# A change to a kernel

A Trainium2 kernel in raw Bass. Each change is traced through the code before it is run; then its result is given, and at the end why.

## The inputs

From the reference program:

~~~python
kernel_name = 'mk_conv_seq_d4_conv_nchw256_r4_f172ab'
~~~

The reference program's inputs, by name, type and shape:

~~~text
x: float32 [8, 64, 16, 16]
L0_conv_Wq: float32 [8, 64]
L0_conv_bq: float32 [8]
L0_conv_Wk: float32 [8, 64]
L0_conv_bk: float32 [8]
L0_conv_Wv: float32 [32, 64]
L0_conv_bv: float32 [32]
L0_conv_Wo: float32 [64, 32]
L0_conv_bo: float32 [64]
L0_conv_gamma: float32 [1]
L1_conv_Wq: float32 [8, 64]
L1_conv_bq: float32 [8]
L1_conv_Wk: float32 [8, 64]
L1_conv_bk: float32 [8]
L1_conv_Wv: float32 [64, 64]
L1_conv_bv: float32 [64]
L2_conv_gamma0: float32 [64]
L2_conv_beta0: float32 [64]
L2_conv_w0: float32 [64, 64, 3, 3]
L2_conv_gamma1: float32 [64]
L2_conv_beta1: float32 [64]
L2_conv_w1: float32 [64, 64, 3, 3]
L3_conv_weight: float32 [4, 4, 16]
L3_conv_bias: float32 [4, 16]
~~~

## The kernel

This version passes the check below. Parts that the changes do not touch are left out, as marked.

~~~python
from contextlib import ExitStack
import concourse.bass as bass
import numpy as np
from concourse import mybir
F32 = mybir.dt.float32
F16 = mybir.dt.float16
BF16 = mybir.dt.bfloat16
U32 = mybir.dt.uint32
ALU = mybir.AluOpType
ACT = mybir.ActivationFunctionType
AX = mybir.AxisListType
P = 128
B, C, H, W = 8, 64, 16, 16
G = 2
PAIRS = B // G
N = H * W
CH = N // P
FREE = PAIRS * N
LAYERS = 2
ITERS = LAYERS * PAIRS
CQ = C // 8
CV = C // 2
PARTS = ((0, 0), (0, 1), (1, 0), (1, 1), (0, 2), (2, 0), (1, 2), (2, 1))
SPLIT = 3
BLOCK = 32
PART_ROWS = (0, 64, 96)
TAPS = 9
WP = W + 2
HALF = 512
Q = 4
CJ = C // Q
NTOT = B * N
BN_EPS = 1e-5
M2 = 2
WARM = (4, 13, 2, 14, 3, 15)
WARM_START = (6, 1, 2)
WARM_ATTENTION = (1, 1, 4, 2)
E_SQUARE_MIN = 1e-37
FP16_ROOM = 128.0
(P_BQK0, P_BQK1, P_GAMMA, P_BO, P_BV0, P_BV1, P_BNG0, P_BNB0, P_BNG1, P_BNB1,
 P_BIAS3) = range(11)
P_W3 = 11
P_COLS = P_W3 + Q * Q
K_ID = 0
K_MH = K_ID + P
K_FIRST = K_MH + 1
K_AVG = K_FIRST
K_DIF = K_AVG + P
K_REP = K_DIF + P
K_ONES = K_REP + P
K_MASKJ = K_ONES + P
K_HOT = K_MASKJ + C
K_EXPO = K_HOT + Q
K_EPSN = K_EXPO + Q
K_OWN = K_EPSN + C
K_COLS = K_OWN + G * P
A_P0, A_V0, A_O0, A_P1, A_V1 = (P * n for n in range(5))
A_COLS = 5 * P
def constants():
    part = np.arange(P)
    same_c = part[:, None] % C == part[None, :] % C
    same_g = part[:, None] // C == part[None, :] // C
    k = np.zeros((P, K_COLS), np.float32)
    k[:, K_ID:K_ID + P] = np.eye(P)
    k[:, K_AVG:K_AVG + P] = 0.5 * same_c
    k[:, K_DIF:K_DIF + P] = np.where(same_c, np.where(same_g, 0.5, -0.5), 0)
    k[:, K_REP:K_REP + P] = (part[:, None] % CJ == part[None, :] % CJ) / NTOT
    k[:, K_ONES:K_ONES + P] = 1.0 / (P * C * TAPS)
    k[:, K_MASKJ:K_MASKJ + C] = part[:, None] % CJ == part[None, :C] % CJ
    k[:, K_HOT:K_HOT + Q] = (part[:, None] % C) // CJ == np.arange(Q)
    k[:, K_EXPO] = -0.5
    k[:, K_EXPO + 1:K_EXPO + Q] = -0.5 * k[:, K_HOT + 1:K_HOT + Q]
    k[:C, K_EPSN:K_EPSN + C] = BN_EPS * NTOT * np.eye(C)
    k[:, K_MH] = -0.5
    for g in range(G):
        k[:, K_OWN + g * P:K_OWN + (g + 1) * P] = same_c * (part[:, None] // C == g)
    return k
def selectors():
    out = np.zeros((P, 3, P), np.float16)
    out[:, 0] = np.eye(P)
    for g in range(G):
        for n, pair in enumerate(PARTS):
            for o in range(2):
                for ch in range(CQ):
                    row = PART_ROWS[pair[o]] + (o * G + g) * CQ + ch
                    out[row, 1 + o, g * C + n * CQ + ch] = 1.0
    return out
def build(nc, x, attn_w, params, consts, select, conv_w, out):
    with ExitStack() as ctx:
        def sb(name, shape, dt=F32):
            return ctx.enter_context(nc.sbuf_tensor(name, shape, dt))
        def sem(name):
            return ctx.enter_context(nc.semaphore(name))
# ... lines 94 to 96 left out
        kst = sb("kst", [P, K_COLS])
        half = sb("half", [P, 3, P], F16)
# ... lines 99 to 103 left out
        qk = sb("qk", [P, ITERS, 2, N], BF16)
        vt = sb("vt", [P, 2, CH, P])
        negmax = sb("negmax", [P, 2, G * CH])
        total = sb("total", [P, 2, G * CH])
        lntot = sb("lntot", [P, 2, G * CH])
        shift = sb("shift", [P, 2, CH, P])
        shift_t = sb("shift_t", [P, 2, N], BF16)
        ones16 = sb("ones16", [P, P], BF16)
        probs = sb("probs", [P, 2, G, CH, N])
        stats = [sb(f"stats{n}", [P, 6 * k]) for n, k in ((0, PAIRS), (1, PAIRS), (2, 1))]
        mv = [sb(f"mv{n}", [P, 2]) for n in range(3)]
        npre = sb("npre", [P, 1])
        nxm = sb("nxm", [P, 1])
        nscale = sb("nscale", [P, 1])
        rstd = [sb(f"rstd{n}", [P, 1]) for n in range(2)]
        bn_s = [sb(f"bn_s{n}", [P, 1]) for n in range(2)]
        bn_b = [sb(f"bn_b{n}", [P, 1]) for n in range(2)]
        bn_t = [sb(f"bn_t{n}", [P, 8]) for n in range(2)]
        sign = [sb(f"sign{n}", [P, TAPS, C]) for n in range(2)]
        taps = [sb(f"taps{n}", [P, TAPS, C], BF16) for n in range(2)]
        wabs = [sb(f"wabs{n}", [P, 1]) for n in range(2)]
        esq, einv, eps1 = (sb(name, [P, 1]) for name in ("esq", "einv", "eps1"))
        emean = sb("emean", [P, 2])
        z0 = [sb(f"z0{n}", [P, N]) for n in range(2)]
        act32 = sb("act32", [P, FREE])
        base = sb("base", [P, N])
        conv_in = [[sb(f"conv_in{n}{g}", [P, PAIRS, H + 2, WP], F16) for g in range(G)] for n in range(2)]
# ... lines 131 to 135 left out
        cov_q = sb("cov_q", [P, Q, Q])
# ... lines 137 to 154 left out
        banks = [ctx.enter_context(nc.psum_tensor(f"bank{n}", [P, HALF], F32)) for n in range(8)]
# ... lines 156 to 158 left out
        pb_conv = [[banks[n] for n in ns] for ns in ((0, 1, 4, 5), (6, 7, 2, 0))]
        pb_small = banks[3]
        pb_e = banks[5]
        pb_yt = banks[4:6]
        pb_gram = banks[1]
        pb_out = pb_conv[1]
        pb_warm = banks[6]
        pb_q = banks[0]
        pb_mean = banks[7]
        R_COL = 8
        pb_bias = banks[4]
        pb_means = banks[2]
        x_in = [sem(f"x_in{n}") for n in range(PAIRS)]
        p0_in, vo0_in, aw1_in = sem("p0_in"), sem("vo0_in"), sem("aw1_in")
        prm_in, id_in, half_in, kst_in = sem("prm_in"), sem("id_in"), sem("half_in"), sem("kst_in")
        cw_in = [sem(f"cw_in{n}") for n in range(2)]
        pads_set = sem("pads_set")
        wv0_mm, wv0_set, const0_set = sem("wv0_mm"), sem("wv0_set"), sem("const0_set")
        gbo_set = sem("gbo_set")
# ... lines 178 to 184 left out
        rows_mm, rows_out = sem("rows_mm"), sem("rows_out")
        shift_set, ones16_set = sem("shift_set"), sem("ones16_set")
        pow2_out = sem("pow2_out")
        t_mm, exp_out = sem("t_mm"), sem("exp_out")
        pv_mm, x_out = sem("pv_mm"), sem("x_out")
        dve_step, w3_set = sem("dve_step"), sem("w3_set")
        sign_out, taps_out = sem("sign_out"), sem("taps_out")
        wabs_out, e_mm = sem("wabs_out"), sem("e_mm")
        bn_v, pivot_set = sem("bn_v"), sem("pivot_set")
        comb_mm = sem("comb_mm")
        stats0_raw, stats0_out, eps1_set = sem("stats0_raw"), sem("stats0_out"), sem("eps1_set")
        var_out, rstd_out = sem("var_out"), sem("rstd_out")
        scale_out, shift0_set = sem("scale_out"), sem("shift0_set")
        shift_part, eps_set = sem("shift_part"), sem("eps_set")
        act_out, hi0_out, hi1_out = sem("act_out"), sem("hi0_out"), sem("hi1_out")
        hi1_dve = sem("hi1_dve")
        lo0_out, lo1_out, lo1_first = sem("lo0_out"), sem("lo1_out"), sem("lo1_first")
        conv_mm, stats_out, z0_out = sem("conv_mm"), sem("stats_out"), sem("z0_out")
        base_out, last_stats, x_last = sem("base_out"), sem("last_stats"), sem("x_last")
        yc_out, pre_out, xc_out = sem("yc_out"), sem("pre_out"), sem("xc_out")
        yt_mm, yt_out = sem("yt_mm"), sem("yt_out")
        gram_mm, cov_out, cov_mm = sem("gram_mm"), sem("cov_out"), sem("cov_mm")
        sum_mm, zc_out = sem("sum_mm"), sem("zc_out")
        sum_out, means_mm = sem("sum_out"), sem("means_mm")
        pivot_out, root_out, root2_out, piv_out = sem("pivot_out"), sem("root_out"), sem("root2_out"), sem("piv_out")
# ... lines 210 to 215 left out
        def x_of(i):
            lay, b = divmod(i, PAIRS)
            return xs[lay][:, b * N:(b + 1) * N]
        def wait_x(eng, i):
            if i < PAIRS:
                eng.wait_ge(x_in[i], 16)
            else:
                eng.wait_ge(x_out, i - PAIRS + 1)
        def mixed(i):
            return pb_pv[:, 0:N] if i < ITERS - 1 else pb_v[:, 0:N]
        def lanes(g):
            return slice(g * C, (g + 1) * C)
        def quarter(q):
            return slice(q * N, (q + 1) * N)
        def proj(i):
            return (banks[7] if i in (1, 3) else pb_pv)[:, N:2 * N]
        def bias_of(i):
            return P_BQK0 if i < PAIRS else P_BQK1
        def tops(t):
            return t.bitcast(BF16)[:, 1::2]
        def shifts_of(i, part):
            return shift[:, i % 2].rearrange("p u (g c) -> p g u c", g=G)[:, :, :, part]
        def shift_tops(i, part):
            view = shift[:, i % 2].bitcast(BF16)
            return view.rearrange("p u (g c) -> p g u c", g=G)[:, :, :, 2 * part + 1]
        def padded(t, rows, q):
            return t[rows, q, 1:H + 1, 1:W + 1]
        def img(ap):
            return ap.rearrange("p (r w) -> p r w", r=H)
        @block.sync
        def _(sp):
            sp.dma_start(xs[0][:, quarter(0)], x[:, quarter(0)]).then_inc(x_in[0], 16)
            sp.dma_start(prm[:], params).then_inc(prm_in, 16)
            sp.dma_start(xs[0][:, quarter(1)], x[:, quarter(1)]).then_inc(x_in[1], 16)
            sp.dma_start(half[:], select).then_inc(half_in, 16)
            for b in range(2, PAIRS):
                sp.dma_start(xs[0][:, quarter(b)], x[:, quarter(b)]).then_inc(x_in[b], 16)
            sp.dma_start(aw[:, A_P1:], attn_w[:, A_P1:]).then_inc(aw1_in, 16)
            sp.dma_start(kst[:, 0:K_FIRST], consts[:, 0:K_FIRST]).then_inc(id_in, 16)
            for n in range(2):
                sp.dma_start(cw[n][:], conv_w[n].rearrange("p (t c) -> p t c", t=TAPS)).then_inc(cw_in[n], 16)
            sp.dma_start(kst[:, K_FIRST:], consts[:, K_FIRST:]).then_inc(kst_in, 16)
            for k in range(2):
                sp.wait_ge(res_act, k + 1)
# ... lines 260 to 264 left out
        def _(pool):
# ... lines 266 to 269 left out
            def later_parts(i):
                pool.wait_ge(part0_out, i + 1)
                pool.wait_ge(part2_out, i)
                some = cut[PART_ROWS[1]:P, i]
                nc.gpsimd.tensor_tensor(some, some, tops(some), ALU.subtract).then_inc(part1_out, 1)
                pool.wait_ge(part1_out, i + 1)
                some = cut[PART_ROWS[2]:P, i]
                nc.gpsimd.tensor_tensor(some, some, tops(some), ALU.subtract).then_inc(part2_out, 1)
            def shifts(i):
                pool.wait_ge(ln_out, i + 1)
                pool.wait_ge(part2_out, 2 if i == 0 else min(max(i + 2, PAIRS), ITERS))
                if i == 0:
                    pool.wait_ge(shift_set, 1)
# ... lines 283 to 299 left out
            for i in range(ITERS - 1):
# ... lines 301 to 304 left out
                if 1 <= i < len(zeroed):
                    pool.wait_ge(part2_out, min(max(i + 4, PAIRS), ITERS))
                    nc.gpsimd.memset(zeroed[i], 0).then_inc(pads_set, 1)
                    pool.wait_ge(pads_set, i + 1)
            pool.wait_ge(prm_in, 16)
            pool.wait_ge(x_out, PAIRS)
            nc.gpsimd.tensor_scalar(base[:], x_of(ITERS - 1), prm[:, P_BV1:P_BV1 + 1], 1.0,
                                    ALU.add, ALU.mult).then_inc(base_out, 1)
            pool.wait_ge(base_out, 1)
            pool.wait_ge(id_in, 16)
            mh = kst[:, K_MH:K_MH + 1]
            for n in range(2):
                pool.wait_ge(sign_out, n + 1)
                pool.wait_ge(pow2_out, n + 1)
                nc.gpsimd.tensor_scalar(taps[n][:], sign[n][:], bn_t[n][:, 2:3], 1.0,
                                        ALU.mult, ALU.mult).then_inc(taps_out, 1)
            for n in range(2):
                pool.wait_ge(var_out, n + 1)
                if n == 1:
                    pool.wait_ge(lo1_out, PAIRS - 1)
                nc.gpsimd.tensor_tensor(rstd[n][:], mv[n][:, 1:2], mh, ALU.pow).then_inc(rstd_out, 1)
                pool.wait_ge(rstd_out, n + 1)
                pool.wait_ge(z0_out, n + 1)
                nc.gpsimd.tensor_tensor(bn_s[n][:], bn_t[n][:, 4:5], rstd[n][:], ALU.mult).then_inc(scale_out, 1)
                pool.wait_ge(scale_out, n + 1)
                nc.gpsimd.tensor_tensor(bn_b[n][:], mv[n][:, 0:1], bn_s[n][:], ALU.mult).then_inc(shift_part, 1)
                pool.wait_ge(shift_part, n + 1)
                nc.gpsimd.tensor_tensor(bn_b[n][:], bn_t[n][:, 5:6], bn_b[n][:], ALU.subtract).then_inc(shift0_set, 1)
                pool.wait_ge(shift0_set, n + 1)
                for q in range(1, PAIRS):
                    pool.wait_ge(act_out, n * (PAIRS - 1) + q)
                    if q == 1:
                        pool.wait_ge(hi1_dve, n + 1)
                    else:
                        pool.wait_ge(hi1_out, n * (PAIRS - 1) + q)
                    nc.gpsimd.tensor_tensor(padded(conv_in[n][1], lanes(0), q), img(act32[lanes(1), quarter(q)]),
                                            padded(conv_in[n][1], lanes(1), q), ALU.subtract).then_inc(lo1_out, 1)
            pool.wait_ge(lo1_out, 2 * (PAIRS - 1))
            expo = [kst[:, K_EXPO + q:K_EXPO + q + 1] for q in range(Q)]
            pivot = tt[:].rearrange("p i r -> p (i r)")[:, ::2 * Q + 1]
            pool.wait_ge(pivot_out, 1)
            nc.gpsimd.tensor_tensor(root[:], pivot[:, 0:2], kst[:, K_EXPO:K_EXPO + 2], ALU.pow).then_inc(root_out, 1)
            pool.wait_ge(root_out, 1)
            pool.wait_ge(pivot_out, 2)
# ... lines 349 to 353 left out
        def _(act):
# ... lines 355 to 358 left out
            def value_weights():
                nc.scalar.activation(gbo[:], prm[:, P_BO:P_BO + 1], ACT.Identity,
                                     scale=prm[:, P_GAMMA:P_GAMMA + 1]).then_inc(gbo_set, 1)
                act.wait_ge(wv0_mm, 1)
                nc.scalar.activation(wv0[:], pb_e[:, 0:P], ACT.Identity,
                                     scale=prm[:, P_GAMMA:P_GAMMA + 1]).then_inc(wv0_set, 1)
                act.wait_ge(gbo_set, 1)
                nc.scalar.activation(const0[:], pb_e[:, P:P + 1], ACT.Identity, scale=prm[:, P_GAMMA:P_GAMMA + 1],
                                     bias=gbo[:]).then_inc(const0_set, 1)
            def totals(i, g):
                if i >= 2:
                    act.wait_ge(shift_out, i - 1)
                act.wait_ge(max_out, 2 * i + g + 1)
                for t in range(CH):
                    n = g * CH + t
                    part = pb_s[(2 * i + g) % 3][:, t * N:(t + 1) * N]
                    nc.scalar.activation(part, part, ACT.Exp,
                                         bias=negmax[:, i % 2, n:n + 1],
                                         accum_out=total[:, i % 2, n:n + 1]).then_inc(total_out, 1)
                if g == 1:
                    act.wait_ge(total_out, 4 * i + 4)
                    nc.scalar.activation(lntot[:, i % 2, :], total[:, i % 2, :], ACT.Ln).then_inc(ln_out, 1)
            def exps(i):
                if i >= 2:
                    act.wait_ge(pv_mm, i - 1)
                for g in range(G):
                    act.wait_ge(t_mm, 2 * i + g + 1)
                    nc.scalar.activation(probs[:, i % 2, g], pb_t[g][:].rearrange("p (t n) -> p t n", t=CH),
                                         ACT.Exp).then_inc(exp_out, 1)
            def shift_rows(i):
                act.wait_ge(rows_mm, i + 1)
                if i >= 2:
                    act.wait_ge(t_mm, 2 * (i - 1))
                nc.scalar.activation(shift_t[:, i % 2, :], pb_rows, ACT.Identity).then_inc(rows_out, 1)
            value_weights()
            totals(0, 0)
# ... lines 395 to 405 left out
                if i + 1 < ITERS:
                    shift_rows(i + 1)
            for n in range(2):
                act.wait_ge(cw_in[n], 16)
                nc.scalar.activation(sign[n][:], cw[n][:], ACT.Sign).then_inc(sign_out, 1)
            act.wait_ge(last_stats, 1)
            nc.scalar.activation(xs[LAYERS][:, quarter(PAIRS - 1)], mixed(ITERS - 1), ACT.Identity).then_inc(x_last, 1)
            act.wait_ge(x_last, 1)
            for n in range(2):
                act.wait_ge(rstd_out, n + 1)
                act.wait_ge(z0_out, n + 1)
                act.wait_ge(pads_set, 4)
                beta = bn_t[n][:, 5:6]
                for g, hi_out in enumerate((hi0_out, hi1_out)):
                    rows = lanes(g)
                    nc.scalar.activation(padded(conv_in[n][g], rows, 0), img(z0[n][rows]), ACT.Relu,
                                         scale=rstd[n][rows], bias=beta[rows]).then_inc(hi_out, 1)
                act.wait_ge(shift0_set, n + 1)
                for q in range(1, PAIRS):
                    src = xs[LAYERS][:, quarter(q)] if n == 0 else pb_conv[0][q][:, 0:N]
                    if n == 1:
                        act.wait_ge(lo0_out, q + 1)
                        act.wait_ge(lo1_out, q)
                    nc.scalar.activation(act32[:, quarter(q)], src, ACT.Relu, scale=bn_s[n][:],
                                         bias=bn_b[n][:]).then_inc(act_out, 1)
                    if q >= 2:
                        rows = lanes(1)
                        nc.scalar.activation(padded(conv_in[n][1], rows, q), img(src[rows]), ACT.Relu,
                                             scale=bn_s[n][rows], bias=bn_b[n][rows]).then_inc(hi1_out, 1)
            act.wait_ge(comb_mm, 3)
            act.wait_ge(pivot_set, 2)
            nc.scalar.activation(npre[:], pb_small[:, 0:1], ACT.Identity, scale=nscale[:],
                                 bias=nxm[:]).then_inc(pre_out, 1)
            act.wait_ge(pre_out, 1)
            for q in range(PAIRS):
                nc.scalar.activation(xc[:, quarter(q)], xs[LAYERS][:, quarter(q)], ACT.Identity,
                                     bias=npre[:]).then_inc(xc_out, 1)
            for q in range(PAIRS):
                act.wait_ge(yt_mm, q + 1)
                nc.scalar.activation(yt[:, 2 * q:2 * q + 2],
                                     pb_yt[q % 2][:, 0:2 * P].rearrange("p (k g c) -> p k g c", k=2, g=G),
                                     ACT.Identity).then_inc(yt_out, 1)
            act.wait_ge(sum_mm, 1)
            nc.scalar.activation(dmean[:], pb_bias[:, 0:1], ACT.Identity, scale=-2.0 / NTOT).then_inc(dmean_out, 1)
            act.wait_ge(dmean_out, 1)
            for q in range(2):
                nc.scalar.activation(zc[:, quarter(q)], yc[:, quarter(q)], ACT.Identity,
                                     bias=dmean[:]).then_inc(zc_out, 1)
            act.wait_ge(root_out, 1)
            for n in range(2):
                if n:
                    act.wait_ge(hot_out, 1)
                nc.scalar.activation(hot01[n][:], hot01[0][:] if n else hot, ACT.Identity,
                                     scale=root[:, n:n + 1]).then_inc(hot_out, 1)
            for q in range(2, PAIRS):
                nc.scalar.activation(zc[:, quarter(q)], yc[:, quarter(q)], ACT.Identity,
                                     bias=dmean[:]).then_inc(zc_out, 1)
            for k in range(0, PAIRS, 2):
                act.wait_ge(fin_mm, k + 1)
                nc.scalar.activation(res[:, k], pb_out[k][:, 0:N], ACT.Identity,
                                     bias=prm[:, P_BIAS3:P_BIAS3 + 1]).then_inc(res_act, 1)
        @block.tensor
        def _(pe):
            mm = nc.tensor.matmul
            ident = kst[:, K_ID:K_ID + P]
            def value_weights():
                pe.wait_ge(vo0_in, 16)
                pe.wait_ge(prm_in, 16)
                mm(pb_e[:, 0:P], aw[0:C, A_V0:A_V0 + P], aw[0:C, A_O0:A_O0 + P], start=True, stop=True)
                mm(pb_e[:, P:P + 1], aw[0:C, A_O0:A_O0 + P], prm[0:C, P_BV0:P_BV0 + 1],
                   start=True, stop=True).then_inc(wv0_mm, 1)
            one = nc.const_aps.tensor(1.0, (P, 1), BF16)
            filler, filled = one.to_broadcast([P, P]), one.to_broadcast([P, HALF])
            def keep_warm(count, bank=pb_warm):
                for _ in range(count):
                    mm(bank[:], filler, filled, start=True, stop=True)
            def project(i):
                wait_x(pe, i)
                if i in (0, PAIRS):
                    pe.wait_ge(p0_in if i == 0 else aw1_in, 16)
                if i >= 2:
                    pe.wait_ge(part0_out, i - 1 if i < PAIRS else i)
                w = A_P0 if i < PAIRS else A_P1
                mm(proj(i), aw[:, w:w + P], x_of(i), start=True, stop=True).then_inc(proj_mm, 1)
            def replicate(i):
                pe.wait_ge(part2_out, i + 1)
                if i == 0:
                    pe.wait_ge(half_in, 16)
                else:
                    pe.wait_ge(qk_out, i)
                for o in range(2):
                    last = mm(pb_rep[:, o * N:(o + 1) * N], half[:, 1 + o, :], tops(cut[:, i]), start=True, stop=True)
                last.then_inc(rep_mm, 1)
            def values(i):
                if i >= PAIRS:
# ... lines 501 to 507 left out
                for t in range(CH):
                    last = mm(pb_v[:, t * P:(t + 1) * P], x_of(i)[:, t * P:(t + 1) * P], wv,
                              start=True, stop=True)
                last.then_inc(v_mm, 1)
            def scores(i):
                pe.wait_ge(qk_out, i + 1)
# ... lines 514 to 543 left out
            def shifts_to_rows(i):
                pe.wait_ge(shift_out, i + 1)
                pe.wait_ge(v_out, i + 1)
                tops = shift[:, i % 2].bitcast(BF16)
                for u in range(CH):
                    last = mm(pb_rows[:, u * P:(u + 1) * P], tops[:, u, 1::2], half[:, 0, :], start=True, stop=True)
                last.then_inc(rows_mm, 1)
            def mix(i):
# ... lines 552 to 561 left out
                for g in range(G):
                    pe.wait_ge(exp_out, 2 * i + g + 1)
                    for t in range(CH):
                        last = mm(mixed(i)[g * C:(g + 1) * C], vt[:, i % 2, t, g * C:(g + 1) * C],
                                  probs[:, i % 2, g, t, :], start=(t == 0 and i < ITERS - 1), stop=(t == CH - 1),
                                  skip_group_check=(i == ITERS - 1))
                last.then_inc(pv_mm, 1)
            keep_warm(WARM_START[0], pb_t[0])
            project(0)
# ... lines 571 to 603 left out
            def combine(n, some):
                for g in range(G):
                    last = mm(pb_small[:, (PAIRS * g + some.start) * 6:(PAIRS * g + some.stop) * 6],
                              kst[:, K_OWN + g * P:K_OWN + (g + 1) * P],
                              stats[n][:, some.start * 6:some.stop * 6], start=True, stop=True)
                if some.stop == PAIRS:
                    last.then_inc(comb_mm, 1)
            def conv_taps(n, q, some):
                for k in some:
                    dy, dx = divmod(k, 3)
                    for g in range(G):
                        last = mm(img(pb_conv[n][q][lanes(g), 0:N]), taps[n][:, k, :],
                                  conv_in[n][g][:, q, dy:dy + H, dx:dx + W],
                                  start=(k == 0), stop=(k == TAPS - 1))
                if k == TAPS - 1:
                    last.then_inc(conv_mm, 1)
            def inputs_ready(n, q):
                pe.wait_ge(lo0_out, n * PAIRS + q + 1)
                if q == 0:
                    pe.wait_ge(lo1_first, n + 1)
                else:
                    pe.wait_ge(lo1_out, n * (PAIRS - 1) + q)
            def conv(n, q):
                inputs_ready(n, q)
                conv_taps(n, q, range(TAPS))
            def transposed(q):
                pe.wait_ge(yc_out, q + 1)
                if q >= 2:
                    pe.wait_ge(yt_out, q - 1)
                for k in range(2):
                    col = (2 * q + k) * P
                    last = nc.tensor.transpose(pb_yt[q % 2][:, k * P:(k + 1) * P], yc[:, col:col + P], ident)
                last.then_inc(yt_mm, 1)
            def gram(q):
                pe.wait_ge(yt_out, q + 1)
                for k in range(2 * q, 2 * q + 2):
                    for g in range(G):
                        last = mm(pb_gram[lanes(g), 0:C], yt[:, k, g, 0:C], yt[:, k, g, :],
                                  start=(g == 1 and k == 0), stop=(k == FREE // P - 1), skip_group_check=True)
                if q == PAIRS - 1:
                    last.then_inc(gram_mm, 1)
            pe.wait_ge(kst_in, 16)
            pe.wait_ge(wabs_out, 2)
            for n in range(2):
                last = mm(pb_mean[:, n:n + 1], kst[:, K_ONES:K_ONES + P], wabs[n][:],
                          start=True, stop=True)
            last.then_inc(e_mm, 1)
            pe.wait_ge(x_out, ITERS - 1)
            pe.wait_ge(stats0_out, PAIRS - 1)
# ... lines 653 to 655 left out
            keep_warm(WARM[1], pb_q)
            pe.wait_ge(taps_out, 1)
            pe.wait_ge(x_last, 1)
            for q in range(PAIRS):
                conv(0, q)
            pe.wait_ge(eps1_set, 1)
            pe.wait_ge(stats_out, PAIRS - 1)
            combine(1, range(PAIRS - 1))
            pe.wait_ge(stats_out, PAIRS)
            combine(1, range(PAIRS - 1, PAIRS))
            keep_warm(WARM[3])
            pe.wait_ge(taps_out, 2)
            conv(1, 0)
            conv(1, 1)
            pe.wait_ge(bn_v, 1)
            mm(pb_small[:, 0:1], kst[:, K_AVG:K_AVG + P], mv[2][:, 0:1], start=True, stop=True).then_inc(comb_mm, 1)
            conv(1, 2)
            mm(pb_gram[lanes(0), 0:C], kst[0:C, K_ID:K_ID + C], kst[0:C, K_EPSN:K_EPSN + C],
               start=True, stop=False, skip_group_check=True)
            inputs_ready(1, PAIRS - 1)
            conv_taps(1, PAIRS - 1, range(0, 4))
            transposed(0)
            conv_taps(1, PAIRS - 1, range(4, TAPS))
            transposed(1)
            transposed(2)
            gram(0)
            transposed(3)
            gram(1)
            gram(2)
            gram(3)
            keep_warm(WARM[4])
            pe.wait_ge(sum_out, 1)
            mm(pb_means[:, 0:Q], kst[:, K_REP:K_REP + P], sum_q[:], start=True, stop=True).then_inc(means_mm, 1)
            mm(pb_bias[:, 0:1], kst[:, K_AVG:K_AVG + P], sum_all[:], start=True, stop=True).then_inc(sum_mm, 1)
            pe.wait_ge(cov_out, 1)
            mm(pb_small[:, R_COL:R_COL + Q * Q], kst[:, K_REP:K_REP + P],
               cov_q[:].rearrange("p i r -> p (i r)"), start=True, stop=True).then_inc(cov_mm, 1)
            keep_warm(WARM[5])
            pe.wait_ge(fw_out, 1)
            weights = final_w[:].rearrange("p q j -> p (q j)")
            for k in range(0, PAIRS, 2):
                pe.wait_ge(zc_out, k + 2)
                for g in range(G):
                    for half_out in range(2):
                        last = mm(pb_out[k + g][lanes(half_out), 0:N], weights[lanes(g)],
                                  zc[lanes(g), quarter(k + half_out)], start=True, stop=True)
                    last.then_inc(fin_mm, 1)
        @block.vector
        def _(dve):
            ve = nc.vector
            steps = [0]
            def step(ins):
                ins.then_inc(dve_step, 1)
                steps[0] += 1
                dve.wait_ge(dve_step, steps[0])
            dve.wait_ge(prm_in, 16)
            def power_of_two(n):
                t, col = bn_t[n], (P_BNG0, P_BNG1)[n]
                step(ve.tensor_reduce(t[:, 0:1], prm[:, col:col + 2], AX.X, ALU.max, apply_absolute_value=True))
                step(ve.tensor_scalar(t[:, 1:2], t[:, 0:1], 1e-30, 1.0 / FP16_ROOM, ALU.max, ALU.mult))
                step(ve.tensor_scalar(t[:, 2:3].bitcast(U32), t[:, 1:2].bitcast(U32), 0x7F800000, None,
                                      ALU.bitwise_and))
                ve.reciprocal(t[:, 3:4], t[:, 2:3]).then_inc(pow2_out, 1)
                dve.wait_ge(pow2_out, n + 1)
                step(ve.tensor_scalar(t[:, 4:6], prm[:, col:col + 2], t[:, 3:4], None, ALU.mult))
            def weight_sum(n):
                dve.wait_ge(cw_in[n], 16)
                ve.tensor_reduce(wabs[n][:], cw[n][:], AX.XY, ALU.add,
                                 apply_absolute_value=True).then_inc(wabs_out, 1)
            def maxima(i, g):
                if i >= 2:
                    dve.wait_ge(shift_out, i - 1)
                dve.wait_ge(s_mm, 2 * i + g + 1)
                ve.tensor_reduce(negmax[:, i % 2, g * CH:(g + 1) * CH],
                                 pb_s[(2 * i + g) % 3][:].rearrange("p (t n) -> p t n", t=CH),
                                 AX.X, ALU.max, negate=True).then_inc(max_out, 1)
            def first_parts(i):
                dve.wait_ge(proj_mm, i + 1)
                bias = bias_of(i)
                ve.tensor_scalar(cut[:, i], proj(i), prm[:, bias:bias + 1], None, ALU.add).then_inc(part0_out, 1)
            def later_parts(i):
                dve.wait_ge(part0_out, i + 1)
                some = cut[PART_ROWS[1]:P, i]
                ve.tensor_tensor(some, some, tops(some), ALU.subtract).then_inc(part1_out, 1)
                dve.wait_ge(part1_out, i + 1)
                some = cut[PART_ROWS[2]:P, i]
                ve.tensor_tensor(some, some, tops(some), ALU.subtract).then_inc(part2_out, 1)
            def queries_keys(i):
                dve.wait_ge(rep_mm, i + 1)
                ve.tensor_copy(qk[:, i].rearrange("p o n -> p (o n)"), pb_rep[:]).then_inc(qk_out, 1)
            def values_out(i):
                dve.wait_ge(v_mm, i + 1)
                if i >= 2:
                    dve.wait_ge(pv_mm, i - 1)
                ve.tensor_copy(vt[:, i % 2],
                               pb_v[:, 0:CH * P].rearrange("p (t c) -> p t c", t=CH)).then_inc(v_out, 1)
            def add_shortcut(i):
                lay, b = divmod(i, PAIRS)
                dve.wait_ge(pv_mm, i + 1)
                if i == 0:
                    dve.wait_ge(const0_set, 1)
                const = const0[:] if lay == 0 else prm[:, P_BV1:P_BV1 + 1]
                cols = slice(b * N, (b + 1) * N)
                ve.scalar_tensor_tensor(xs[lay + 1][:, cols], mixed(i), const, xs[lay][:, cols],
                                        ALU.add, ALU.add).then_inc(x_out, 1)
            def statistics(b):
                dve.wait_ge(x_out, ITERS - PAIRS + b + 1)
                some = stats[0][:, 6 * b:6 * b + 6]
                ve.bn_stats(some, xs[LAYERS][:, b * N:(b + 1) * N]).then_inc(stats0_out if b else stats0_raw, 1)
                if b == 0:
                    dve.wait_ge(stats0_raw, 1)
                    ve.tensor_scalar(some[:, M2:M2 + 1], some[:, M2:M2 + 1], BN_EPS * PAIRS * N, None,
                                     ALU.add).then_inc(stats0_out, 1)
# ... lines 769 to 802 left out
            dve.wait_ge(pv_mm, ITERS)
            ve.bn_stats(stats[0][:, 6 * 3:], mixed(ITERS - 1)).then_inc(last_stats, 1)
            dve.wait_ge(last_stats, 1)
            dve.wait_ge(kst_in, 16)
            def first_inputs(n):
                if n == 1:
                    dve.wait_ge(lo1_first, 1)
                step(ve.tensor_scalar(act32[:, quarter(0)], z0[n][:], rstd[n][:], bn_t[n][:, 5:6],
                                      ALU.mult, ALU.add))
                for g, (hi_out, lo_out) in enumerate(((hi0_out, lo0_out), (hi1_out, lo1_first))):
                    dve.wait_ge(hi_out, n * (PAIRS, PAIRS - 1)[g] + 1)
                    ve.scalar_tensor_tensor(padded(conv_in[n][g], lanes(1 - g), 0),
                                            img(act32[lanes(g), quarter(0)]), 0.0,
                                            padded(conv_in[n][g], lanes(g), 0),
                                            ALU.max, ALU.subtract).then_inc(lo_out, 1)
            def high_parts(n, q):
                dve.wait_ge(act_out, n * (PAIRS - 1) + q)
                if q == 1:
                    ve.tensor_copy(padded(conv_in[n][1], lanes(1), q),
                                   img(act32[lanes(1), quarter(q)])).then_inc(hi1_dve, 1)
                ve.tensor_copy(padded(conv_in[n][0], lanes(0), q),
                               img(act32[lanes(0), quarter(q)])).then_inc(hi0_out, 1)
            def low_part(n, q):
                dve.wait_ge(hi0_out, n * PAIRS + q + 1)
                ve.tensor_tensor(padded(conv_in[n][0], lanes(1), q), img(act32[lanes(0), quarter(q)]),
                                 padded(conv_in[n][0], lanes(0), q), ALU.subtract).then_inc(lo0_out, 1)
            def conv0_statistics(q):
                dve.wait_ge(conv_mm, q + 1)
                ve.bn_stats(stats[1][:, 6 * q:6 * q + 6], pb_conv[0][q][:, 0:N]).then_inc(stats_out, 1)
            for n in range(2):
                if n == 0:
                    dve.wait_ge(e_mm, 1)
                    step(ve.tensor_copy(emean[:], pb_mean[:, 0:2]))
                    step(ve.tensor_tensor(esq[:], emean[:, 0:1], emean[:, 0:1], ALU.mult))
                dve.wait_ge(comb_mm, n + 1)
                ve.bn_aggr(mv[n][:], pb_small[:, 0:2 * 6 * PAIRS]).then_inc(var_out, 1)
                dve.wait_ge(var_out, n + 1)
                t = bn_t[n]
                src = xs[LAYERS][:, quarter(0)] if n == 0 else pb_conv[0][0][:, 0:N]
                ve.tensor_scalar(z0[n][:], src, mv[n][:, 0:1], bn_t[n][:, 4:5], ALU.subtract,
                                 ALU.mult).then_inc(z0_out, 1)
                dve.wait_ge(rstd_out, n + 1)
                dve.wait_ge(z0_out, n + 1)
                dve.wait_ge(pads_set, 4)
                first_inputs(n)
                high_parts(n, 1)
                low_part(n, 1)
                if n == 0:
# ... lines 851 to 853 left out
                    conv0_statistics(0)
                    step(ve.reciprocal(einv[:], esq[:]))
                    high_parts(0, 3)
                    low_part(0, 3)
                    step(ve.tensor_scalar(eps1[:], einv[:], BN_EPS * PAIRS * N, None, ALU.mult))
                    dve.wait_ge(stats_out, 1)
                    ve.tensor_tensor(stats[1][:, M2:M2 + 1], stats[1][:, M2:M2 + 1], eps1[:],
                                     ALU.add).then_inc(eps1_set, 1)
                    conv0_statistics(1)
                    ve.tensor_scalar(nscale[:], emean[:, 1:2], -1.0, None, ALU.mult).then_inc(pivot_set, 1)
                    ve.tensor_scalar(nxm[:], mv[0][:, 0:1], -1.0, None, ALU.mult).then_inc(pivot_set, 1)
                    conv0_statistics(2)
                    conv0_statistics(3)
                else:
                    high_parts(1, 2)
                    dve.wait_ge(conv_mm, PAIRS + 1)
                    step(ve.bn_stats(stats[2][:], pb_conv[1][0][:, 0:N]))
                    ve.bn_aggr(mv[2][:], stats[2][:]).then_inc(bn_v, 1)
                    low_part(1, 2)
                    high_parts(1, 3)
                    low_part(1, 3)
            for q in range(PAIRS):
                dve.wait_ge(conv_mm, PAIRS + q + 1)
                dve.wait_ge(xc_out, q + 1)
                ve.scalar_tensor_tensor(yc[:, quarter(q)], pb_conv[1][q][:, 0:N], emean[:, 1:2],
                                        xc[:, quarter(q)], ALU.mult, ALU.add,
                                        accum_out=sums[:, q:q + 1]).then_inc(yc_out, 1)
            dve.wait_ge(yc_out, PAIRS)
            step(ve.tensor_reduce(sum_all[:], sums[:], AX.X, ALU.add))
            ve.tensor_scalar(sum_q[:], hot, sum_all[:], None, ALU.mult).then_inc(sum_out, 1)
            dve.wait_ge(gram_mm, 1)
            step(ve.tensor_tensor(gmask[:].rearrange("p q j -> p (q j)"), pb_gram[:, 0:C],
                                  kst[:, K_MASKJ:K_MASKJ + C], ALU.mult))
            step(ve.tensor_reduce(cov[:, 0:Q], gmask[:], AX.X, ALU.add))
            ve.tensor_tensor(cov_q[:], cov[:].unsqueeze(1).to_broadcast([P, Q, Q]),
                             hot.unsqueeze(2).to_broadcast([P, Q, Q]),
                             ALU.mult).then_inc(cov_out, 1)
            dve.wait_ge(means_mm, 1)
            step(ve.tensor_copy(means[:], pb_means[:, 0:Q]))
            step(ve.tensor_tensor(dd[:], means[:].unsqueeze(2).to_broadcast([P, Q, Q]),
                                  means[:].unsqueeze(1).to_broadcast([P, Q, Q]), ALU.mult))
            dve.wait_ge(cov_mm, 1)
            dve.wait_ge(w3_set, 1)
            rep = pb_small[:, R_COL:R_COL + Q * Q].rearrange("p (i r) -> p i r", i=Q)
            step(ve.tensor_tensor(tt[:, :, 0:Q], rep, dd[:], ALU.subtract))
            def products(j):
                left, cols = Q - 1 - j, 2 * Q - 1 - j
                row = tt[:, j:j + 1, j + 1:].to_broadcast([P, left, cols])
                lij = tt[:, j, j + 1:Q].unsqueeze(2).to_broadcast([P, left, cols])
                return tt[:, j + 1:, j + 1:], upd[:, j + 1:, j + 1:], row, lij
            below, some, row, lij = products(0)
            step(ve.tensor_tensor(some, row, lij, ALU.mult))
            ve.scalar_tensor_tensor(below, below, tt[:, 0, 0:1], some,
                                    ALU.mult, ALU.subtract).then_inc(pivot_out, 1)
            for j in range(1, Q - 1):
                below, some, row, lij = products(j)
# ... lines 910 to 920 left out
            ve.scalar_tensor_tensor(final_w[:], kst[:, K_MASKJ:K_MASKJ + C].rearrange("p (q j) -> p q j", q=Q),
                                    piv[:], coef[:].unsqueeze(2).to_broadcast([P, Q, CJ]),
                                    ALU.mult, ALU.mult).then_inc(fw_out, 1)
            for k in range(1, PAIRS, 2):
                dve.wait_ge(fin_mm, k + 1)
                ve.tensor_scalar(res[:, k], pb_out[k][:, 0:N], prm[:, P_BIAS3:P_BIAS3 + 1], None,
                                 ALU.add).then_inc(res_dve, 1)
def kernel(**inputs):
# ... lines 929 to 931 left out
    def halves(m):
        return np.concatenate([m, m], axis=0)
    def diagonal(m, rows=C):
        out = np.zeros((P, P), m.dtype)
        out[0:m.shape[0], 0:m.shape[1]] = m
        out[rows:rows + m.shape[0], C:C + m.shape[1]] = m
        return out
    x = a["x"].reshape(G, PAIRS, C, N).transpose(0, 2, 1, 3).reshape(P, FREE)
    def projection(wq, wk):
        out = np.zeros((P, P // BLOCK, 2, G, CQ), wq.dtype)
        for g in range(G):
            rows = slice(g * C, (g + 1) * C)
            out[rows, :, 0, g] = wq.T[:, None, :]
            out[rows, :, 1, g] = wk.T[:, None, :]
        return out.reshape(P, P)
# ... lines 947 to 953 left out
        both = np.concatenate([a[f"L{lay}_conv_b{o}"] for o in "qqkk"])
# ... lines 955 to 971 left out
    t = {name: nc.dram_tensor(name, v.shape, mybir.dt.from_np(v.dtype), kind="ExternalInput").ap()
         for name, v in arrays.items()}
    out = nc.dram_tensor("out", (P, FREE), F32, kind="ExternalOutput").ap()
# ... lines 975 to 981 left out
~~~

## The check

Each version is built for the chip and then run in the instruction-level simulator with its race detector on. The run must end, and the outputs must be finite and agree with the reference within bounds. A version can fail by a data race, a semaphore race, a deadlock, NaN or inf, wrong values, a read of memory that it has not written, or a refusal by the build. The simulator fills memory that was never written with NaN and refuses most reads of bytes that still belong to an earlier tile.

## Change 1, to the kernel above

~~~diff
--- before.py
+++ after.py
@@ -32,7 +32,7 @@
 NTOT = B * N
 BN_EPS = 1e-5
 M2 = 2
-WARM = (4, 13, 2, 14, 3, 15)
+WARM = (4, 13, 2, 9, 3, 15)
 WARM_START = (6, 1, 2)
 WARM_ATTENTION = (1, 1, 4, 2)
 E_SQUARE_MIN = 1e-37
@@ -52,7 +52,7 @@
 K_HOT = K_MASKJ + C
 K_EXPO = K_HOT + Q
 K_EPSN = K_EXPO + Q
-K_OWN = K_EPSN + C
+K_OWN = K_EPSN + Q * Q
 K_COLS = K_OWN + G * P
 A_P0, A_V0, A_O0, A_P1, A_V1 = (P * n for n in range(5))
 A_COLS = 5 * P
@@ -70,7 +70,8 @@
     k[:, K_HOT:K_HOT + Q] = (part[:, None] % C) // CJ == np.arange(Q)
     k[:, K_EXPO] = -0.5
     k[:, K_EXPO + 1:K_EXPO + Q] = -0.5 * k[:, K_HOT + 1:K_HOT + Q]
-    k[:C, K_EPSN:K_EPSN + C] = BN_EPS * NTOT * np.eye(C)
+    k[:, K_EPSN:K_EPSN + Q * Q] = (BN_EPS * NTOT / G * k[:, K_HOT:K_HOT + Q, None]
+                                   * np.eye(Q)).reshape(P, Q * Q)
     k[:, K_MH] = -0.5
     for g in range(G):
         k[:, K_OWN + g * P:K_OWN + (g + 1) * P] = same_c * (part[:, None] // C == g)
@@ -110,9 +111,11 @@
         shift_t = sb("shift_t", [P, 2, N], BF16)
         ones16 = sb("ones16", [P, P], BF16)
         probs = sb("probs", [P, 2, G, CH, N])
-        stats = [sb(f"stats{n}", [P, 6 * k]) for n, k in ((0, PAIRS), (1, PAIRS), (2, 1))]
-        mv = [sb(f"mv{n}", [P, 2]) for n in range(3)]
+        stats = [sb(f"stats{n}", [P, 6 * k]) for n, k in ((0, PAIRS), (1, PAIRS))]
+        mv = [sb(f"mv{n}", [P, 2]) for n in range(2)]
         npre = sb("npre", [P, 1])
+        act_sum = sb("act_sum", [P, 1])
+        tap_all = sb("tap_all", [P, G, C])
         nxm = sb("nxm", [P, 1])
         nscale = sb("nscale", [P, 1])
         rstd = [sb(f"rstd{n}", [P, 1]) for n in range(2)]
@@ -165,7 +168,9 @@
         pb_warm = banks[6]
         pb_q = banks[0]
         pb_mean = banks[7]
-        R_COL = 8
+        R_COL = 64
+        pb_taps = banks[2][:, N:N + C]
+        pb_pivot = banks[1][:, N:N + 1]
         pb_bias = banks[4]
         pb_means = banks[2]
         x_in = [sem(f"x_in{n}") for n in range(PAIRS)]
@@ -191,13 +196,15 @@
         sign_out, taps_out = sem("sign_out"), sem("taps_out")
         wabs_out, e_mm = sem("wabs_out"), sem("e_mm")
         bn_v, pivot_set = sem("bn_v"), sem("pivot_set")
+        tap_mm, tap_sum_out = sem("tap_mm"), sem("tap_sum_out")
+        pivot_mm = sem("pivot_mm")
         comb_mm = sem("comb_mm")
         stats0_raw, stats0_out, eps1_set = sem("stats0_raw"), sem("stats0_out"), sem("eps1_set")
         var_out, rstd_out = sem("var_out"), sem("rstd_out")
         scale_out, shift0_set = sem("scale_out"), sem("shift0_set")
         shift_part, eps_set = sem("shift_part"), sem("eps_set")
         act_out, hi0_out, hi1_out = sem("act_out"), sem("hi0_out"), sem("hi1_out")
-        hi1_dve = sem("hi1_dve")
+        hi1_dve, hi1_first = sem("hi1_dve"), sem("hi1_first")
         lo0_out, lo1_out, lo1_first = sem("lo0_out"), sem("lo1_out"), sem("lo1_first")
         conv_mm, stats_out, z0_out = sem("conv_mm"), sem("stats_out"), sem("z0_out")
         base_out, last_stats, x_last = sem("base_out"), sem("last_stats"), sem("x_last")
@@ -336,7 +343,7 @@
                     if q == 1:
                         pool.wait_ge(hi1_dve, n + 1)
                     else:
-                        pool.wait_ge(hi1_out, n * (PAIRS - 1) + q)
+                        pool.wait_ge(hi1_out, n * (PAIRS - 2) + q - 1)
                     nc.gpsimd.tensor_tensor(padded(conv_in[n][1], lanes(0), q), img(act32[lanes(1), quarter(q)]),
                                             padded(conv_in[n][1], lanes(1), q), ALU.subtract).then_inc(lo1_out, 1)
             pool.wait_ge(lo1_out, 2 * (PAIRS - 1))
@@ -412,29 +419,36 @@
             nc.scalar.activation(xs[LAYERS][:, quarter(PAIRS - 1)], mixed(ITERS - 1), ACT.Identity).then_inc(x_last, 1)
             act.wait_ge(x_last, 1)
             for n in range(2):
+                if n == 1:
+                    act.wait_ge(tap_mm, 1)
+                    nc.scalar.activation(tap_all[:], pb_taps.unsqueeze(1).to_broadcast([P, G, C]),
+                                         ACT.Identity).then_inc(tap_sum_out, 1)
                 act.wait_ge(rstd_out, n + 1)
                 act.wait_ge(z0_out, n + 1)
                 act.wait_ge(pads_set, 4)
                 beta = bn_t[n][:, 5:6]
-                for g, hi_out in enumerate((hi0_out, hi1_out)):
-                    rows = lanes(g)
-                    nc.scalar.activation(padded(conv_in[n][g], rows, 0), img(z0[n][rows]), ACT.Relu,
-                                         scale=rstd[n][rows], bias=beta[rows]).then_inc(hi_out, 1)
+                rows = lanes(0)
+                nc.scalar.activation(padded(conv_in[n][0], rows, 0), img(z0[n][rows]), ACT.Relu,
+                                     scale=rstd[n][rows], bias=beta[rows]).then_inc(hi0_out, 1)
                 act.wait_ge(shift0_set, n + 1)
                 for q in range(1, PAIRS):
                     src = xs[LAYERS][:, quarter(q)] if n == 0 else pb_conv[0][q][:, 0:N]
                     if n == 1:
                         act.wait_ge(lo0_out, q + 1)
                         act.wait_ge(lo1_out, q)
-                    nc.scalar.activation(act32[:, quarter(q)], src, ACT.Relu, scale=bn_s[n][:],
-                                         bias=bn_b[n][:]).then_inc(act_out, 1)
-                    if q >= 2:
-                        rows = lanes(1)
-                        nc.scalar.activation(padded(conv_in[n][1], rows, q), img(src[rows]), ACT.Relu,
-                                             scale=bn_s[n][rows], bias=bn_b[n][rows]).then_inc(hi1_out, 1)
-            act.wait_ge(comb_mm, 3)
+                    if n == 1 and q == 1:
+                        nc.scalar.activation(act32[:, quarter(q)], src, ACT.Relu, scale=bn_s[n][:],
+                                             bias=bn_b[n][:], accum_out=act_sum[:]).then_inc(act_out, 1)
+                    else:
+                        nc.scalar.activation(act32[:, quarter(q)], src, ACT.Relu, scale=bn_s[n][:],
+                                             bias=bn_b[n][:]).then_inc(act_out, 1)
+                    g, hi_out = (0, hi0_out) if q == 1 else (1, hi1_out)
+                    rows = lanes(g)
+                    nc.scalar.activation(padded(conv_in[n][g], rows, q), img(src[rows]), ACT.Relu,
+                                         scale=bn_s[n][rows], bias=bn_b[n][rows]).then_inc(hi_out, 1)
+            act.wait_ge(pivot_mm, 1)
             act.wait_ge(pivot_set, 2)
-            nc.scalar.activation(npre[:], pb_small[:, 0:1], ACT.Identity, scale=nscale[:],
+            nc.scalar.activation(npre[:], pb_pivot, ACT.Identity, scale=nscale[:],
                                  bias=nxm[:]).then_inc(pre_out, 1)
             act.wait_ge(pre_out, 1)
             for q in range(PAIRS):
@@ -639,7 +653,7 @@
                 for k in range(2 * q, 2 * q + 2):
                     for g in range(G):
                         last = mm(pb_gram[lanes(g), 0:C], yt[:, k, g, 0:C], yt[:, k, g, :],
-                                  start=(g == 1 and k == 0), stop=(k == FREE // P - 1), skip_group_check=True)
+                                  start=(k == 0), stop=(k == FREE // P - 1), skip_group_check=True)
                 if q == PAIRS - 1:
                     last.then_inc(gram_mm, 1)
             pe.wait_ge(kst_in, 16)
@@ -663,24 +677,31 @@
             combine(1, range(PAIRS - 1))
             pe.wait_ge(stats_out, PAIRS)
             combine(1, range(PAIRS - 1, PAIRS))
+            pe.wait_ge(taps_out, 2)
+            for k in range(TAPS):
+                last = mm(pb_taps, half[:, 0, :], taps[1][:, k, :], start=(k == 0), stop=(k == TAPS - 1))
+            last.then_inc(tap_mm, 1)
             keep_warm(WARM[3])
-            pe.wait_ge(taps_out, 2)
+            pe.wait_ge(z0_out, 2)
+            mm(pb_small[:, R_COL:R_COL + Q * Q], kst[:, K_REP:K_REP + P], kst[:, K_EPSN:K_EPSN + Q * Q],
+               start=True, stop=False, skip_group_check=True)
             conv(1, 0)
+            pe.wait_ge(tap_sum_out, 1)
+            pe.wait_ge(act_out, PAIRS)
+            pe.wait_ge(hi0_out, PAIRS + 2)
+            mm(pb_pivot, tap_all[:].rearrange("p g c -> p (g c)"), act_sum[:],
+               start=True, stop=True).then_inc(pivot_mm, 1)
             conv(1, 1)
-            pe.wait_ge(bn_v, 1)
-            mm(pb_small[:, 0:1], kst[:, K_AVG:K_AVG + P], mv[2][:, 0:1], start=True, stop=True).then_inc(comb_mm, 1)
             conv(1, 2)
-            mm(pb_gram[lanes(0), 0:C], kst[0:C, K_ID:K_ID + C], kst[0:C, K_EPSN:K_EPSN + C],
-               start=True, stop=False, skip_group_check=True)
             inputs_ready(1, PAIRS - 1)
-            conv_taps(1, PAIRS - 1, range(0, 4))
+            conv_taps(1, PAIRS - 1, range(0, 5))
             transposed(0)
-            conv_taps(1, PAIRS - 1, range(4, TAPS))
             transposed(1)
+            conv_taps(1, PAIRS - 1, range(5, TAPS))
+            gram(0)
             transposed(2)
-            gram(0)
+            gram(1)
             transposed(3)
-            gram(1)
             gram(2)
             gram(3)
             keep_warm(WARM[4])
@@ -689,7 +710,8 @@
             mm(pb_bias[:, 0:1], kst[:, K_AVG:K_AVG + P], sum_all[:], start=True, stop=True).then_inc(sum_mm, 1)
             pe.wait_ge(cov_out, 1)
             mm(pb_small[:, R_COL:R_COL + Q * Q], kst[:, K_REP:K_REP + P],
-               cov_q[:].rearrange("p i r -> p (i r)"), start=True, stop=True).then_inc(cov_mm, 1)
+               cov_q[:].rearrange("p i r -> p (i r)"), start=False, stop=True,
+               skip_group_check=True).then_inc(cov_mm, 1)
             keep_warm(WARM[5])
             pe.wait_ge(fw_out, 1)
             weights = final_w[:].rearrange("p q j -> p (q j)")
@@ -809,8 +831,10 @@
                     dve.wait_ge(lo1_first, 1)
                 step(ve.tensor_scalar(act32[:, quarter(0)], z0[n][:], rstd[n][:], bn_t[n][:, 5:6],
                                       ALU.mult, ALU.add))
-                for g, (hi_out, lo_out) in enumerate(((hi0_out, lo0_out), (hi1_out, lo1_first))):
-                    dve.wait_ge(hi_out, n * (PAIRS, PAIRS - 1)[g] + 1)
+                ve.tensor_scalar(padded(conv_in[n][1], lanes(1), 0), img(act32[lanes(1), quarter(0)]), 0.0, None,
+                                 ALU.max).then_inc(hi1_first, 1)
+                for g, done, lo_out in ((1, (hi1_first, n + 1), lo1_first), (0, (hi0_out, n * PAIRS + 1), lo0_out)):
+                    dve.wait_ge(*done)
                     ve.scalar_tensor_tensor(padded(conv_in[n][g], lanes(1 - g), 0),
                                             img(act32[lanes(g), quarter(0)]), 0.0,
                                             padded(conv_in[n][g], lanes(g), 0),
@@ -820,8 +844,9 @@
                 if q == 1:
                     ve.tensor_copy(padded(conv_in[n][1], lanes(1), q),
                                    img(act32[lanes(1), quarter(q)])).then_inc(hi1_dve, 1)
-                ve.tensor_copy(padded(conv_in[n][0], lanes(0), q),
-                               img(act32[lanes(0), quarter(q)])).then_inc(hi0_out, 1)
+                else:
+                    ve.tensor_copy(padded(conv_in[n][0], lanes(0), q),
+                                   img(act32[lanes(0), quarter(q)])).then_inc(hi0_out, 1)
             def low_part(n, q):
                 dve.wait_ge(hi0_out, n * PAIRS + q + 1)
                 ve.tensor_tensor(padded(conv_in[n][0], lanes(1), q), img(act32[lanes(0), quarter(q)]),
@@ -860,15 +885,12 @@
                     ve.tensor_tensor(stats[1][:, M2:M2 + 1], stats[1][:, M2:M2 + 1], eps1[:],
                                      ALU.add).then_inc(eps1_set, 1)
                     conv0_statistics(1)
-                    ve.tensor_scalar(nscale[:], emean[:, 1:2], -1.0, None, ALU.mult).then_inc(pivot_set, 1)
+                    ve.tensor_scalar(nscale[:], emean[:, 1:2], -1.0 / (G * N), None, ALU.mult).then_inc(pivot_set, 1)
                     ve.tensor_scalar(nxm[:], mv[0][:, 0:1], -1.0, None, ALU.mult).then_inc(pivot_set, 1)
                     conv0_statistics(2)
                     conv0_statistics(3)
                 else:
                     high_parts(1, 2)
-                    dve.wait_ge(conv_mm, PAIRS + 1)
-                    step(ve.bn_stats(stats[2][:], pb_conv[1][0][:, 0:N]))
-                    ve.bn_aggr(mv[2][:], stats[2][:]).then_inc(bn_v, 1)
                     low_part(1, 2)
                     high_parts(1, 3)
                     low_part(1, 3)
~~~

### Trace

1. Hunks in order.
- `WARM[3]` goes 14 to 9: filler on bank 6.
- `K_EPSN` shrinks from C to Q*Q columns with new contents; `K_OWN` and `K_COLS` move down by 48.
- `stats[2]` and `mv[2]` go; `act_sum` [P,1] and `tap_all` [P,G,C] come.
- `R_COL` goes 8 to 64; `pb_taps` is bank 2 columns 256:320; `pb_pivot` is bank 1 column 256.
- Semaphores `tap_mm`, `tap_sum_out`, `pivot_mm`, `hi1_first` are added.
- Pool's `hi1_out` threshold changes.
- ACT copies the tap sums, drops the g=1 first high part, adds the g=0 part for q=1, takes `accum_out`, and reads `pb_pivot`.
- `gram` starts on k==0 for both g.
- PE gets tap sums, an epsilon matmul, the pivot matmul and a new tail order; `cov_mm` accumulates.
- DVE writes the g=1 first high part, swaps the g order, drops the q=1 hi0 copy, rescales `nscale`, and drops the `bn_v` block.

2. Constants. `K_HOT` is filled before `K_EPSN`. `k[:, K_HOT:K_HOT+Q, None] * np.eye(Q)` is (128,4,1) times (4,4), so (128,4,4), reshaped to 128x16. Element [p,i,r] is EPS*NTOT/2 where p is hot in i and i=r. Through `K_REP` (1/NTOT on rows with equal p%16, 8 rows, 2 of them hot for a given i) the result is EPS on i=r. Formerly the gram diagonal of lanes 0 held EPS*NTOT, and after the mask and `K_REP` this also gave EPS at r=i. The values agree. `K_OWN` is used by name, so the shift follows.

3. Does the epsilon survive until `start=False`? It is written to bank 3 columns 64:80 with `start=True`. A later start on bank 3 would clear its bits. The printed matmuls on `pb_small` are `combine(0)` and `combine(1)`, both earlier, and `cov_mm`. The old `mm(pb_small[:, 0:1]...)` is removed. The means go to bank 2, the bias to bank 4, fillers to bank 6. The bits stay set, so `cov_mm` adds.

4. Does the epsilon write collide with DVE's `bn_aggr(mv[1]...)` read of bank 3? PE holds `wait_ge(z0_out, 2)`. The second `z0_out` comes from the instruction issued after `dve.wait_ge(var_out, 2)`, so `bn_aggr` has completed. ACT no longer reads bank 3 for `npre`.

5. `hi0_out` has two producers within one n. n=0: ACT q=0 gives 1, ACT q=1 gives 2, and DVE gives 3 and 4 for q=2,3. Can DVE's 3 overtake ACT's 2? `low_part(0,1)` waits for `hi0_out >= 2` before the later `high_parts` calls; the q=2 calls are in lines left out, after this point. n=1: ACT gives 5 only after `rstd_out` 2, which follows DVE's `var_out` 2 and so DVE's 4. ACT q=1 gives 6; `low_part(1,1)` waits for 6; `high_parts(1,2)` then gives 7. PE's `wait_ge(hi0_out, PAIRS + 2)` is 6, reached exactly by ACT's q=1 write. Each threshold has one set of increments.

6. `hi1_out` is now q=2,3 only: 1,2 for n=0 and 3,4 for n=1. Pool waits for `n*(PAIRS-2)+q-1`: n=0 gives 1,2; n=1 gives 3,4. The q=1 branch still uses `hi1_dve`. `lo1_out` keeps three increments per n.

7. `first_inputs`. `step` completes act32 quarter 0; DVE then writes `conv_in[n][1]` lanes 1 from act32 lanes 1, both starting at partition 64. `hi1_first >= n+1` is waited before the subtraction, as a DVE read after write requires. Pads are covered by `dve.wait_ge(pads_set, 4)`. The low part subtracts from max(act32,0), so high plus low still gives the activation. For n=1 the overwrite of quarter 0 waits only for `lo1_first`, now first in order. Is the n=0 g=0 reader still finished? PE's `conv(0,0)` waits for `lo0_out >= 1`, and DVE waits for `conv_mm` in `conv0_statistics` before n=1. That orders it.

8. ACT q=1. For n=1 it waits for `lo0_out >= 2` and `lo1_out >= 1` before overwriting act32 quarter 1. DVE's `hi1_dve` copy for n=0 was consumed by Pool before `lo1_out` 1. The hi0 write reads `src[rows]` in the same lanes and goes to `conv_in[n][0]`, distinct for each n; `pads_set` is already waited. DVE's `high_parts(n,1)` still waits for `act_out`, so `low_part` sees act32.

9. Tap sums. PE waits for `taps_out >= 2`. Pool makes both taps before its `var_out` loop, so no cycle arises. The operands are fp16 identity and bf16 taps; `conv_taps` already mixes these dtypes. Identity times taps summed over nine k gives [128,64] in bank 2 columns 256:320, within one bank. Bank 2's attention users are finished: PE passed `x_last` before `conv(0,0)`. ACT reads after `tap_mm`, while PE writes banks 6 and 3. `conv(1,2)` is the next writer of bank 2, behind `pe.wait_ge(tap_sum_out, 1)`.

10. Pivot. The lhsT is `tap_all` viewed as [128,128], the rhs `act_sum` [128,1], both fp32. `act_sum` is written by the ACT instruction that raises `act_out` to 4 (three for n=0, then q=1), and PE waits for `PAIRS`, which is 4. Bank 1 was read by that instruction and by the hi0 one; both waits precede the write. DVE's bank 1 statistics ended before `combine(1)`. Output (g,c) sums tap sums times activations over 512 pixels, alike for both g, since `tap_all` holds the same tap sums for both g; both lane halves of taps serve the same weights. `nscale` divides by G*N = 512. Border pixels make this an approximate mean, but it is only a shift: `dmean` removes the residual through `sum_all`, and `dd` corrects the covariance.

11. Does gram clear or collide with the pivot in bank 1? `gram(0)` waits for `yt_out >= 1`; ACT issues that after `wait_ge(pre_out, 1)`, so `pb_pivot` has been read. Starts for g=0 on partitions 0:64 and g=1 on 64:128 touch different quadrants, and the PSUM page of the Trainium skill states that the clear covers bank times written quadrants. Neither erases the other; k=1 to 7 accumulate.

12. Tail order. `transposed(0)` and `transposed(1)` need `yc_out` 1 and 2, hence `conv_mm` 5 and 6, `xc_out`, and `pivot_mm`: all earlier on PE. Taps 5..8 finish conv(1,3), then `gram(0)`, `transposed(2)` (yt_out 1), `gram(1)`, `transposed(3)` (yt_out 2, yc_out 4, conv_mm 8). Each wait is on work already issued. Banks 4 and 5 had their ACT reads finished by `inputs_ready(1,3)`, whose `lo1_out` 6 depends on the last `hi1_out`. Bank 0 was released by `z0_out` 2.

13. Cycle test at the n=1 entry. ACT waits for `tap_mm`; PE needs `stats_out` 4 and `taps_out` 2 for it, neither needing ACT's n=1 work. PE's `z0_out` 2 needs DVE after `comb_mm` 2, already issued. `conv(1,0)` then needs ACT's 5th `hi0_out`, available after `tap_mm`. The waits for `bn_v` and the third `comb_mm` are removed together with their producers.

14. Weighing: growth is about half a KiB less 192 bytes. Omitted lines around 851 and 653 hold calls whose exact order is unseen. The riskiest new access is the pivot write into bank 1 beside ACT's reads, closed by `pe.wait_ge(hi0_out, PAIRS + 2)` with `act_out` 4. No fault was found, so the forecast is a pass.

Verdict before the run: it passes the check (chance of passing: 88 in 100).

### Result

The version passed the check. It also gave the right result on a Trainium2 chip.

## Why change 1 passed

A near version failed with a data race:

~~~text
PsumBankConflict: PSUM bank conflict (core 0): PE WRITE(bank1) and the earlier Activation READ(bank1) both use PSUM bank 1, partitions 0-31, and nothing orders them: the earlier instruction is Activation instruction #83 and engine PE is only synchronized with Activation instructions through #82.
Prior Instruction I-425 : ACT Activation out=[dt.float16@conv_in10_set+343:[[1296, 64], [18, 16], [1, 16]]] in=[dt.float32@bank1_set:[[512, 64], [1, 256]], dt.float32@bn_b1_set:[[1, 64], [1, 1]], dt.float32@bn_s1_set:[[1, 64], [1, 1]], 0] func=ActivationFunctionType.Relu  update:S[hi0_out]++1
[cut]
~~~

From that version to this one:

~~~diff
--- before.py
+++ after.py
@@ -689,4 +689,5 @@
             pe.wait_ge(tap_sum_out, 1)
             pe.wait_ge(act_out, PAIRS)
+            pe.wait_ge(hi0_out, PAIRS + 2)
             mm(pb_pivot, tap_all[:].rearrange("p g c -> p (g c)"), act_sum[:],
                start=True, stop=True).then_inc(pivot_mm, 1)
~~~

The easiest place to break is the pivot matmul. `pb_pivot` is `banks[1][:, N:N + 1]`, while conv 0's image 1 occupies columns 0 to 255 of the same bank. For n=1, q=1, ACT reads that image twice: into `act32`, raising `act_out` to 4, then into `conv_in[1][0]`, raising `hi0_out` from 5 to 6. Disjoint columns do not help. The PSUM page of the Trainium skill makes the conflict bank × 32-partition quadrant, between any two engines.

`pe.wait_ge(act_out, PAIRS)` covers only the first read. `pe.wait_ge(hi0_out, PAIRS + 2)` asks for 6 and covers the second. The near version lacks exactly this line. Its message names a PE write to bank 1 against the ACT Relu that reads `bank1`, writes `conv_in10` and updates `hi0_out`, instruction #83, with PE synchronized only through #82. By the code's order #82 is likely the `act32` activation, which directly precedes it.

The count 6 is unambiguous: DVE raises `hi0_out` to 7 only after `low_part(1, 1)` has waited for 6. The later bank 1 writer, `gram(0)`, waits for `yt_out`, which ACT raises after `npre` has read `pb_pivot`.

The trace in hindsight. The forecast was right. Step 10 decided it: it lists both ACT reads of bank 1 and the two waits that cover them, and step 5 shows that 6 is reached exactly by ACT's q=1 write. Step 10's claim that both lane halves carry the same weights rests on the left-out input layout, and step 9's claim that bank 2 is free rests partly on left-out attention lines. Step 5 placed the q=2 calls of n=0 in left-out lines. The simulator pass settles these doubts for the checker. The right result on the chip supports the values there.

To carry over. When a change places a new matmul output in unused columns of a PSUM bank, list every read and write of that bank by another engine and check that the writer waits for the last one of each engine, not just for the read that produces its operand.
